# A change to a kernel

A Trainium2 kernel in Tile for eight cores. Each change is traced through the code before it is run; then its result is given, and at the end why.

## The inputs

From the reference program:

~~~python
kernel_name = 'mk_perceiver_d1_seqx_r4_8a0a61'
~~~

The reference program's inputs, by name, type and shape, before any split over the cores:

~~~text
x: bfloat16 [8, 64, 256]
ctx_1024: bfloat16 [8, 1024, 256]
L0_xattn_Wq: bfloat16 [256, 256]
L0_xattn_Wkv: bfloat16 [32, 256]
L0_xattn_Wc: bfloat16 [256, 256]
L0_attn_wq: bfloat16 [1024, 256]
L0_attn_wk: bfloat16 [1024, 256]
L0_attn_wv: bfloat16 [1024, 256]
L0_attn_wo: bfloat16 [256, 1024]
L0_ffn_rW1: bfloat16 [128, 256]
L0_ffn_rb1: bfloat16 [128]
L0_ffn_ln_g: bfloat16 [128]
L0_ffn_ln_b: bfloat16 [128]
L0_ffn_rW2: bfloat16 [8, 128]
L0_ffn_rb2: bfloat16 [8]
L0_ffn_qW: bfloat16 [8, 256, 256]
L0_ffn_qb: bfloat16 [8, 256]
L0_ffn_kW: bfloat16 [8, 256, 256]
L0_ffn_kb: bfloat16 [8, 256]
L0_ffn_vW: bfloat16 [8, 256, 256]
L0_ffn_vb: bfloat16 [8, 256]
L0_ffn_oW: bfloat16 [8, 256, 256]
L0_ffn_ob: bfloat16 [8, 256]
~~~

## The kernel

This version passes the check below.

~~~python
import numpy as np
import ml_dtypes
import concourse.bass as bass
from concourse import mybir
BF = mybir.dt.bfloat16
F32 = mybir.dt.float32
U16 = mybir.dt.uint16
U32 = mybir.dt.uint32
ACT = mybir.ActivationFunctionType
ALU = mybir.AluOpType
AX = mybir.AxisListType
ENG = mybir.EngineType
NEG = -1.0e30
def input_shard_spec():
    b = ("core_a", "core_b", "hbm")
    return {"x": (b, None, None), "ctx_1024": (b, None, None)}
def _consts():
    p = np.arange(128)[:, None]
    k = np.arange(64)
    two = np.arange(2)[None]
    c128 = np.concatenate([np.eye(128), (p // 32) % 2 == two, (p // 16) % 2 == two], axis=1)
    ind = np.zeros((8, 4, 128))
    for i in range(4):
        for a in range(2):
            ind[2 * i + a, i, 64 * a:64 * a + 64] = 1.0
    nm = np.where(k[None] > k[:, None], NEG, 0.0)
    tri = np.concatenate([nm, nm.T], axis=1)
    bf = lambda a: a.astype(ml_dtypes.bfloat16)
    return bf(c128), bf(ind.reshape(8, 512)), bf(tri)
def kernel(tc, ins, outs):
    nc = tc.nc
    out = outs[0]
    c128, cind, ctri = (nc.inline_tensor(a, name=f"kc{i}") for i, a in enumerate(_consts()))
    from contextlib import ExitStack
    with ExitStack() as st:
        wp = st.enter_context(tc.tile_pool(name="w", bufs=1))
        sp = st.enter_context(tc.tile_pool(name="s", bufs=2))
        pp = st.enter_context(tc.tile_pool(name="pp", bufs=2, space=bass.MemoryType.PSUM))
        p1 = st.enter_context(tc.tile_pool(name="p1", bufs=1, space=bass.MemoryType.PSUM))
        nc.scalar.preload_act_table_set("natural_log_exp_and_others")
        HF = (slice(0, 64), slice(64, 128))
        xd = wp.tile([64, 256], BF, name="xd")
        nc.sync.dma_start(out=xd[:], in_=ins["x"][0, :, :])
        cb = wp.tile([128, 132], BF, name="cb")
        nc.scalar.dma_start(out=cb[:], in_=c128[:, :])
        ident = cb[:, 0:128]
        def tload(name, src, rows, cols):
            t = wp.tile([128, cols // 128, rows], BF, name=name)
            nc.sync.dma_start_transpose(out=t[:], in_=src)
            return t
        WqT = tload("WqT", ins["L0_xattn_Wq"][:, :], 256, 256)
        ctxT = tload("ctxT", ins["ctx_1024"][0, :, :], 1024, 256)
        WkvT = tload("WkvT", ins["L0_xattn_Wkv"][:, :], 32, 256)
        WcT = tload("WcT", ins["L0_xattn_Wc"][:, :], 256, 256)
        wkT = tload("wkT", ins["L0_attn_wk"][:, :], 1024, 256)
        wqT = tload("wqT", ins["L0_attn_wq"][:, :], 1024, 256)
        wvT = tload("wvT", ins["L0_attn_wv"][:, :], 1024, 256)
        woT = tload("woT", ins["L0_attn_wo"][:, :], 256, 1024)
        rW1T = tload("rW1T", ins["L0_ffn_rW1"][:, :], 128, 256)
        eT = []
        for h in range(2):
            d = {}
            for n in ("q", "k", "v", "o"):
                d[n] = tload(f"{n}WT{h}", ins[f"L0_ffn_{n}W"][4 * h:4 * h + 4, :, :].rearrange("e o i -> (e o) i"), 1024, 256)
            for g in range(2):
                eT.append({n: t[:, :, 512 * g:512 * g + 512] for n, t in d.items()})
        dz = wp.tile([128, 128], BF, name="dz")
        nc.vector.memset(dz[:], 0.0)
        epst = wp.tile([128, 1], F32, name="epst")
        nc.vector.memset(epst[:], 1e-5)
        indr = wp.tile([128, 4, 128], BF, name="indr")
        nc.gpsimd.memset(indr[:], 0.0)
        Bt = wp.tile([128, 256], BF, name="Bt")
        nc.gpsimd.memset(Bt[:], 0.0)
        Ct = wp.tile([128, 128], BF, name="Ct")
        nc.gpsimd.memset(Ct[:], 0.0)
        iota = wp.tile([128, 512], U16, name="iota")
        nc.gpsimd.iota(iota[:], pattern=[[1, 512]], base=0, channel_multiplier=0)
        for rh in range(2):
            nc.gpsimd.dma_start(out=indr[64 * rh:64 * rh + 8].rearrange("p a b -> p (a b)"), in_=cind[:, :])
        identf = wp.tile([128, 128], F32, name="identf")
        nc.gpsimd.tensor_copy(identf[:], ident)
        nident = wp.tile([128, 128], BF, name="nident")
        nc.gpsimd.tensor_scalar(nident[:], ident, -1.0, None, op0=ALU.mult)
        maskq = wp.tile([128, 2, 64], BF, name="maskq")
        nc.gpsimd.tensor_copy(maskq[:], cb[:, 128:130].unsqueeze(2).to_broadcast([128, 2, 64]))
        mask2 = wp.tile([128, 2, 64], BF, name="mask2")
        nc.gpsimd.tensor_copy(mask2[:], cb[:, 130:132].unsqueeze(2).to_broadcast([128, 2, 64]))
        V2x = wp.tile([128, 2, 16], BF, name="V2x")
        nc.gpsimd.memset(V2x[:], 0.0)
        mpad = []
        for i in range(7):
            t = wp.tile([128, 128], BF, name=f"mpad{i}")
            nc.gpsimd.memset(t[:], 0.0)
            mpad.append(t)
        o32 = wp.tile([128, 32], BF, name="o32")
        nc.gpsimd.memset(o32[:], 0.0)
        for par in range(2):
            nc.gpsimd.memset(o32[HF[par], 16 * par:16 * par + 16], 1.0)
        ones = wp.tile([128, 128], BF, name="ones")
        nc.gpsimd.memset(ones[:], 1.0)
        identd = wp.tile([64, 2, 64], BF, name="identd")
        nc.gpsimd.tensor_copy(identd[:], cb[0:64, 0:64].unsqueeze(1).to_broadcast([64, 2, 64]))
        tri = wp.tile([64, 128], BF, name="tri")
        nc.gpsimd.dma_start(out=tri[:], in_=ctri[:, :])
        for i, n in enumerate(("qb", "kb", "vb", "ob")):
            nc.gpsimd.dma_start(out=Bt[8 * i:8 * i + 8, :], in_=ins[f"L0_ffn_{n}"][:, :])
        for i, n in enumerate(("rb1", "ln_g", "ln_b")):
            nc.gpsimd.dma_start(out=Ct[i:i + 1, :], in_=ins[f"L0_ffn_{n}"][None, :])
        nc.gpsimd.dma_start(out=Ct[3:4, 0:8], in_=ins["L0_ffn_rb2"][None, :])
        nc.gpsimd.dma_start(out=Ct[8:16, :], in_=ins["L0_ffn_rW2"][:, :])
        i8 = wp.tile([64, 8], F32, name="i8")
        nc.gpsimd.tensor_copy(i8[:], iota[0:64, 0:8])
        V2e = []
        for i in range(2):
            t = wp.tile([128, 2, 8, 2, 16], BF, name=f"V2e{i}")
            nc.gpsimd.memset(t[:], 0.0)
            V2e.append(t)
        acc = p1.tile([128, 512], F32, name="acc", tag="acc")
        xs = acc[0:64, 0:256]
        def psum(shape, dt=F32):
            return pp.tile(shape, dt, name="proj", tag="proj")
        def bank(shape, tag, dt=F32):
            return p1.tile(shape, dt, name=f"b{tag}", tag=tag)
        def mm(o, l, r, start=False):
            nc.tensor.matmul(o, l, r, start=start, stop=True, skip_group_check=True)
        def warm(n, start=False):
            for i in range(n):
                mm(acc[:, 256:384], dz[:], dz[:], start=start and i == 0)
        def layernorm(src, n, P):
            stt = sp.tile([P, 6], F32, name="bst")
            nc.vector.bn_stats(out=stt[:], in_=src)
            ag = sp.tile([P, 2], F32, name="bag")
            nc.vector.bn_aggr(out=ag[:], in_=stt[:])
            r = sp.tile([P, 1], F32, name="rstd")
            nc.scalar.activation(r[:], ag[:, 1:2], ACT.Ln, bias=epst[0:P, :])
            nc.scalar.activation(r[:], r[:], ACT.Exp, scale=-0.5)
            y = sp.tile([P, n], BF, name=f"ln{n}")
            nc.vector.tensor_scalar(y[:], src, ag[:, 0:1], r[:, 0:1], op0=ALU.subtract, op1=ALU.mult)
            return y
        def ln_T(src, name, fill):
            y = layernorm(src, 256, 64)
            warm(fill)
            ps = bank([128, 2, 64], "O")
            for c in range(2):
                mm(ps[:, c, :], y[:, c * 128:(c + 1) * 128], ident[0:64, 0:64], start=(c == 0))
            t = wp.tile([128, 2, 64], BF, name=name)
            nc.vector.tensor_copy(t[:], ps[:])
            return t
        def neg_T(mp, ps, eng=None):
            mm(ps, mp[:], nident[:], start=True)
            t = sp.tile([128, 128], BF, name="mT")
            if eng is None:
                nc.vector.tensor_copy(t[:], ps)
            else:
                nc.scalar.copy(t[:], ps)
            return t
        def rows_max(S, mp, n):
            nc.vector.tensor_reduce(mp[:].rearrange("p (b c) -> p b c", b=2)[:, :, 0:n],
                                    S[:, :, 0:64 * n].rearrange("p b (a k) -> p b a k", k=64), axis=AX.X, op=ALU.max)
        def recip(den, shape):
            l = sp.tile(shape, F32, name="lnden")
            nc.scalar.activation(l[:], den, ACT.Ln)
            r = sp.tile(shape, F32, name="rden")
            nc.scalar.activation(r[:], l[:], ACT.Exp, scale=-1.0)
            return r
        order = tc.manual_schedule(engines={ENG.PE})
        order.__enter__()
        warm(44, start=True)
        xT = ln_T(xd[:], "xT1", 0)
        mm(xs, ident[0:64, 0:64], xd[:], start=True)
        qp = psum([128, 2, 64])
        for c in range(2):
            for k in range(2):
                mm(qp[:, c, :], WqT[:, k, c * 128:(c + 1) * 128], xT[:, k, :], start=(c == 0 and k == 0))
        qpT = wp.tile([128, 2, 64], BF, name="qpT")
        nc.vector.tensor_copy(qpT[:], qp[:])
        warm(6)
        sc = bank([128, 2, 512], "A")
        for c in range(2):
            for h in range(2):
                mm(sc[HF[h], 0, :], qpT[:, c, :], ctxT[:, c, h * 512:(h + 1) * 512], start=(c == 0))
        mkv = bank([128, 8, 32], "B")
        for i in range(8):
            for c in range(2):
                mm(mkv[:, i, :], ctxT[:, c, i * 128:(i + 1) * 128], WkvT[:, c, :], start=(i == 0 and c == 0))
        Qx = wp.tile([128, 2, 2, 64], BF, name="Qx")
        nc.gpsimd.tensor_tensor(Qx[:], qpT[:].unsqueeze(2).to_broadcast([128, 2, 2, 64]),
                                maskq[:].unsqueeze(1).to_broadcast([128, 2, 2, 64]), op=ALU.mult)
        mkr = wp.tile([128, 8, 8, 16], BF, name="mkr")
        nc.scalar.copy(mkr[:], mkv[:, :, 0:16].unsqueeze(2).to_broadcast([128, 8, 8, 16]))
        mvs = wp.tile([128, 8, 16], BF, name="mvs")
        nc.scalar.copy(mvs[:], mkv[:, :, 16:32])
        mx8 = sp.tile([128, 8], F32, name="mx8")
        nc.vector.max(out=mx8[:], in_=sc[:, 0, :])
        ix8 = sp.tile([128, 8], U32, name="ix8")
        nc.vector.max_index(out=ix8[:], in_max=mx8[:], in_values=sc[:, 0, :])
        wps = psum([128, 2, 64])
        nc.tensor.transpose(wps[:].rearrange("p a b -> p (a b)"), mx8[:, 0:1].to_broadcast([128, 128]), identf[:])
        w1s = sp.tile([128, 64], F32, name="w1s")
        nc.scalar.copy(w1s[:], wps[:, 1, :])
        ixf = sp.tile([128, 1], F32, name="ixf")
        nc.vector.tensor_copy(ixf[:], ix8[:, 0:1])
        oh = wp.tile([128, 512], BF, name="oh")
        nc.vector.tensor_scalar(oh[:], iota[:], ixf[:, 0:1], None, op0=ALU.is_equal)
        win = wp.tile([128, 2, 64], BF, name="win")
        nc.vector.tensor_tensor(win[:, 0, :], wps[:, 0, :], w1s[:], op=ALU.is_ge)
        nc.vector.tensor_tensor(win[:, 1, :], wps[:, 0, :], w1s[:], op=ALU.is_lt)
        warm(14)
        ohp = bank([128, 4, 128], "O", BF)
        for i in range(4):
            nc.tensor.transpose(ohp[:, i, :], oh[:, i * 128:(i + 1) * 128], ident)
        ohT = wp.tile([128, 4, 128], BF, name="ohT")
        nc.vector.tensor_tensor(ohT[:], ohp[:], win[:].rearrange("p a b -> p (a b)").unsqueeze(1).to_broadcast([128, 4, 128]), op=ALU.mult)
        warm(6)
        mk = psum([128, 64])
        for i in range(8):
            mm(mk[:], mkr[:, i].rearrange("p a b -> p (a b)"), ohT[:, i % 4, HF[i // 4]], start=(i == 0))
        mv = psum([128, 16])
        for i in range(8):
            for par in range(2):
                mm(mv[HF[par], :], ohT[:, i % 4, HF[i // 4]], mvs[:, i, :], start=(i == 0))
        K2x = wp.tile([128, 2, 64], BF, name="K2x")
        nc.vector.tensor_tensor(K2x[:], mk[:].unsqueeze(1).to_broadcast([128, 2, 64]), mask2[:], op=ALU.mult)
        for par in range(2):
            nc.scalar.copy(V2x[HF[par], par, :], mv[HF[par], :])
        S = bank([128, 2, 512], "A")
        for c in range(2):
            for rh in range(2):
                mm(S[:, rh, c * 128:(c + 1) * 128], Qx[HF[rh], c], K2x[HF[rh]], start=(c == 0))
        rows_max(S, mpad[0], 4)
        ST = bank([128, 2, 512], "B")
        for rh in range(2):
            mm(ST[:, rh, 0:256], K2x[HF[rh]], Qx[HF[rh]], start=True)
        warm(8)
        mT = neg_T(mpad[0], S[:, 0, 0:128])
        warm(2)
        for c in range(2):
            for rh in range(2):
                mm(ST[:, rh, c * 128:(c + 1) * 128], indr[HF[rh], c], mT[HF[rh]])
        PT = sp.tile([128, 2, 2, 2, 64], BF, name="PTx")
        nc.scalar.activation(PT[:].rearrange("p r a b c -> p r (a b c)"), ST[:, :, 0:256], ACT.Exp, scale=0.25)
        Sa = bank([128, 2, 512], "A")
        identd_ = identd[:].rearrange("p a b -> p (a b)")
        for a in range(2):
            mm(Sa[:, a, 0:256], identd_, tri[:, 0:64].unsqueeze(1).to_broadcast([64, 4, 64]), start=True)
        warm(4)
        O = bank([128, 2, 256], "O")
        V2xf = V2x[:].rearrange("p a b -> p (a b)")
        for jj in range(4):
            mm(O[32 * jj:32 * jj + 32, 1, 0:128], o32[:], PT[:, jj // 2, :, jj % 2, :], start=True)
        for jj in range(4):
            mm(O[32 * jj:32 * jj + 32, 0, 0:128], V2xf, PT[:, jj // 2, :, jj % 2, :])
        R = recip(O[:, 1, 0:128], [128, 128])
        OTx = wp.tile([128, 2, 64], BF, name="OTx")
        nc.vector.tensor_tensor(OTx[:].rearrange("p a b -> p (a b)"), O[:, 0, 0:128], R[:], op=ALU.mult)
        STa = bank([128, 2, 512], "B")
        for a in range(2):
            mm(STa[:, a, 0:256], identd_, tri[:, 64:128].unsqueeze(1).to_broadcast([64, 4, 64]), start=True)
        warm(6)
        for c in range(2):
            mm(xs, OTx[:, c, :], WcT[:, c, :])
        warm(10)
        xT2 = ln_T(xs, "xT2", 10)
        warm(3)
        kq = []
        for W in (wkT, wqT):
            t = psum([128, 8, 64])
            for j in range(8):
                for k in range(2):
                    mm(t[:, j, :], W[:, k, j * 128:(j + 1) * 128], xT2[:, k, :], start=(j == 0 and k == 0))
            s = wp.tile([128, 8, 64], BF, name="kT" if W is wkT else "qT")
            nc.scalar.copy(s[:, 0:4, :], t[:, 0:4, :])
            nc.vector.tensor_copy(s[:, 4:8, :], t[:, 4:8, :])
            kq.append(s)
        KT, QT = kq
        va = bank([128, 512], "O")
        for k in range(2):
            wv = wvT[:, k, :].rearrange("p (j b a d) -> p j b a d", j=4, b=2, a=2)
            for jp in range(2):
                mm(va[HF[jp], :], xT2[:, k, :], wv[:, :, jp], start=(k == 0))
        for j in range(8):
            jp, jj = j % 2, j // 2
            for a in range(2):
                mm(Sa[HF[jp], a, jj * 64:(jj + 1) * 64], QT[HF[a], j, :], KT[HF[a], j, :])
        rows_max(Sa, mpad[1], 4)
        V2a = wp.tile([128, 4, 2, 64], BF, name="V2a")
        nc.scalar.copy(V2a[:].rearrange("p a b c -> p (a b c)"), va[:])
        for j in range(8):
            jp, jj = j % 2, j // 2
            for a in range(2):
                mm(STa[HF[jp], a, jj * 64:(jj + 1) * 64], KT[HF[a], j, :], QT[HF[a], j, :])
        warm(8)
        mTa = neg_T(mpad[1], Sa[:, 0, 0:128])
        warm(2)
        for jj in range(4):
            for jp in range(2):
                for a in range(2):
                    mm(STa[HF[jp], a, jj * 64:(jj + 1) * 64], ident[HF[a], 64 * a + jj:64 * a + jj + 1].to_broadcast([64, 64]),
                       mTa[HF[a], 64 * jp:64 * jp + 64])
        PTa = sp.tile([128, 2, 4, 64], BF, name="PTa")
        nc.scalar.activation(PTa[:].rearrange("p a b c -> p a (b c)"), STa[:, :, 0:256], ACT.Exp, scale=0.125)
        warm(8)
        Oa = bank([128, 2, 2, 256], "A")
        for a in range(2):
            for jp in range(2):
                mm(Oa[HF[a], jp, 1, :], ones[HF[jp], 0:64], PTa[HF[jp], a].rearrange("p b c -> p (b c)"), start=True)
        for jj in range(4):
            for a in range(2):
                for jp in range(2):
                    mm(Oa[HF[a], jp, 0, jj * 64:(jj + 1) * 64], V2a[HF[jp], jj, a, :], PTa[HF[jp], a, jj, :])
        la = sp.tile([128, 2, 256], F32, name="la")
        Ra = sp.tile([128, 2, 256], F32, name="Ra")
        for jp in range(2):
            nc.scalar.activation(la[:, jp, :], Oa[:, jp, 1, :], ACT.Ln)
        OTa = wp.tile([128, 2, 4, 64], BF, name="OTa")
        for jp in range(2):
            nc.scalar.activation(Ra[:, jp, :], la[:, jp, :], ACT.Exp, scale=-1.0)
            nc.vector.tensor_tensor(OTa[:, jp].rearrange("p b c -> p (b c)"), Oa[:, jp, 0, :], Ra[:, jp, :], op=ALU.mult)
        ctp = psum([128, 128], BF)
        nc.tensor.transpose(ctp[:], Ct[:], ident)
        CT = wp.tile([128, 128], BF, name="CT")
        nc.scalar.copy(CT[:], ctp[:])
        CTf = wp.tile([128, 2], F32, name="CTf")
        nc.scalar.copy(CTf[:], ctp[:, 1:3])
        warm(12)
        for jp in range(2):
            for jj in range(4):
                mm(xs, OTa[:, jp, jj, :], woT[:, 2 * jj + jp, :])
        warm(10)
        xT3 = ln_T(xs, "xT3", 10)
        G = wp.tile([128, 8, 64], F32, name="G")
        rt = bank([128, 512], "O")
        rr = {}
        def router1():
            hp = rt[0:64, 0:128]
            for k in range(2):
                mm(hp, xT3[:, k, :], rW1T[:, k, :], start=(k == 0))
            mm(hp, ident[:, 0:1].to_broadcast([128, 64]), Ct[:])
            rr["hs"] = layernorm(hp, 128, 64)
        def router2():
            mm(rt[:, 128:192], rr["hs"][:], ident[0:64, 0:64], start=True)
            hT = sp.tile([128, 64], BF, name="hT")
            nc.scalar.activation(hT[:], rt[:, 128:192], ACT.Relu, bias=CTf[:, 1:2], scale=CTf[:, 0:1])
            rr["hT"] = hT
        def router3():
            lp = rt[0:64, 192:200]
            mm(lp, rr["hT"][:], CT[:, 8:16], start=True)
            mm(lp, ident[:, 3:4].to_broadcast([128, 64]), Ct[:, 0:8])
            lg = sp.tile([64, 8], F32, name="lg")
            nc.vector.tensor_copy(lg[:], lp)
            l8 = sp.tile([64, 8], F32, name="l8")
            nc.vector.max(out=l8[:], in_=lg[:])
            li = sp.tile([64, 8], U32, name="li")
            nc.vector.max_index(out=li[:], in_max=l8[:], in_values=lg[:])
            lif = sp.tile([64, 8], F32, name="lif")
            nc.vector.tensor_copy(lif[:], li[:])
            dl = sp.tile([64, 1], F32, name="dl")
            nc.vector.tensor_tensor(dl[:], l8[:, 1:2], l8[:, 0:1], op=ALU.subtract)
            w12 = sp.tile([64, 2], F32, name="w12")
            e2 = sp.tile([64, 1], F32, name="e2")
            nc.scalar.activation(e2[:], dl[:], ACT.Exp)
            ed = sp.tile([64, 1], F32, name="ed")
            nc.vector.tensor_scalar(ed[:], e2[:], 1.0, None, op0=ALU.add)
            nc.vector.reciprocal(w12[:, 0:1], ed[:])
            nc.vector.tensor_tensor(w12[:, 1:2], e2[:], w12[:, 0:1], op=ALU.mult)
            ga = sp.tile([64, 8], F32, name="ga")
            nc.vector.tensor_scalar(ga[:], i8[:], lif[:, 0:1], w12[:, 0:1], op0=ALU.is_equal, op1=ALU.mult)
            gb = sp.tile([64, 8], F32, name="gb")
            nc.vector.tensor_scalar(gb[:], i8[:], lif[:, 1:2], w12[:, 1:2], op0=ALU.is_equal, op1=ALU.mult)
            gates = wp.tile([64, 8], BF, name="gates")
            nc.vector.tensor_tensor(gates[:], ga[:], gb[:], op=ALU.add)
            nc.vector.tensor_copy(mpad[6][0:64, 24:32], gates[:])
            GD = wp.tile([64, 8, 64], BF, name="GD")
            nc.vector.tensor_tensor(GD[:], ident[0:64, 0:64].unsqueeze(1).to_broadcast([64, 8, 64]),
                                    gates[:].unsqueeze(2).to_broadcast([64, 8, 64]), op=ALU.mult)
            rr["GD"] = GD
        def router4():
            mm(rt[:, 0:512], ones[0:64, :], rr["GD"][:], start=True)
            nc.scalar.copy(G[:].rearrange("p a b -> p (a b)"), rt[:])
        def outbias():
            gt = psum([128, 128])
            mm(gt[:], mpad[6][:], ident, start=True)
            gT = wp.tile([128, 64], BF, name="gT")
            nc.scalar.copy(gT[:], gt[:, 0:64])
            rr["gT"] = gT
        def outbias2():
            mm(xs, rr["gT"][:], Bt[:])
        P = [dict() for _ in range(4)]
        def projqk(g):
            W = eT[g]
            qk = psum([128, 2, 2, 2, 64])
            first = True
            for ty in range(2):
                for c in range(2):
                    r = ident[:, 8 * ty + 2 * g:8 * ty + 2 * g + 2].unsqueeze(2).to_broadcast([128, 2, 64])
                    mm(qk[:, ty, :, c, :], Bt[:, c * 128:(c + 1) * 128], r, start=first)
                    first = False
            for ty, n in enumerate("qk"):
                for e in range(2):
                    for c in range(2):
                        for k in range(2):
                            mm(qk[:, ty, e, c, :], W[n][:, k, e * 256 + c * 128:e * 256 + (c + 1) * 128], xT3[:, k, :])
            qks = sp.tile([128, 2, 4, 64], BF, name="qks")
            nc.scalar.copy(qks[:].rearrange("p a b c -> p (a b c)"), qk[:].rearrange("p a b c d -> p (a b c d)"))
            Q4 = sp.tile([128, 4, 2, 64], BF, name="Q4")
            nc.vector.tensor_tensor(Q4[:], qks[:, 0].unsqueeze(2).to_broadcast([128, 4, 2, 64]),
                                    maskq[:].unsqueeze(1).to_broadcast([128, 4, 2, 64]), op=ALU.mult)
            K2 = sp.tile([128, 4, 2, 64], BF, name="K2")
            eng = nc.vector if g == 0 else nc.gpsimd
            eng.tensor_tensor(K2[:], qks[:, 1].unsqueeze(2).to_broadcast([128, 4, 2, 64]),
                              mask2[:].unsqueeze(1).to_broadcast([128, 4, 2, 64]), op=ALU.mult)
            P[g].update(Q4=Q4, K2=K2)
        def projv(g):
            W = eT[g]
            v = psum([128, 2, 128])
            Bv = Bt[:].rearrange("p (j a d) -> p j a d", j=8, a=2)
            for e in range(2):
                idx = 16 + 2 * g + e
                wv = [W["v"][:, k, e * 256:(e + 1) * 256].rearrange("p (j a d) -> p j a d", j=8, a=2) for k in range(2)]
                for par in range(2):
                    mm(v[HF[par], e, :], ident[:, idx:idx + 1].to_broadcast([128, 64]), Bv[:, :, par, :], start=(e == 0))
                for k in range(2):
                    for par in range(2):
                        mm(v[HF[par], e, :], xT3[:, k, :], wv[k][:, :, par, :])
            V2 = V2e[g % 2]
            vv = v[:].rearrange("p e (j d) -> p e j d", j=8)
            nc.vector.tensor_copy(V2[HF[0], :, :, 0, :], vv[HF[0]])
            nc.scalar.copy(V2[HF[1], :, :, 1, :], vv[HF[1]])
            P[g]["V2"] = V2
        def scores(g):
            S = bank([128, 2, 512], "A")
            Q4, K2 = P[g]["Q4"], P[g]["K2"]
            for ec in range(4):
                for rh in range(2):
                    mm(S[:, rh, ec * 128:(ec + 1) * 128], Q4[HF[rh], ec], K2[HF[rh], ec], start=(ec == 0))
            rows_max(S, mpad[2 + g], 8)
            P[g]["S"] = S
        def scoresT(g):
            ST = bank([128, 2, 512], "B")
            Q4, K2 = P[g]["Q4"], P[g]["K2"]
            for ec in range(4):
                for rh in range(2):
                    mm(ST[:, rh, ec * 128:(ec + 1) * 128], K2[HF[rh], ec], Q4[HF[rh], ec], start=(ec == 0))
            P[g]["ST"] = ST
        def maxT(g):
            P[g]["mT"] = neg_T(mpad[2 + g], P[g]["S"][:, 0, 0:128], 1)
        def probs(g):
            ST, mT = P[g]["ST"], P[g]["mT"]
            for ec in range(4):
                for rh in range(2):
                    mm(ST[:, rh, ec * 128:(ec + 1) * 128], indr[HF[rh], ec], mT[HF[rh]])
            PT = sp.tile([128, 2, 4, 2, 64], BF, name="PT")
            nc.scalar.activation(PT[:].rearrange("p r a b c -> p (r a b c)"), ST[:].rearrange("p a b -> p (a b)"), ACT.Exp, scale=0.25)
            P[g]["PT"] = PT
        def pv(g):
            V2, PT = P[g]["V2"], P[g]["PT"]
            O = bank([128, 2, 256], "O")
            for jj in range(4):
                mm(O[32 * jj:32 * jj + 32, 1, :], o32[:], PT[:, jj // 2, :, jj % 2, :], start=True)
            for ec in range(4):
                for jj in range(4):
                    mm(O[32 * jj:32 * jj + 32, 0, ec * 64:(ec + 1) * 64],
                       V2[:, ec // 2, (ec % 2) * 4 + jj].rearrange("p a b -> p (a b)"), PT[:, jj // 2, ec, jj % 2, :])
            R = recip(O[:, 1, :], [128, 256])
            RG = sp.tile([128, 2, 2, 64], F32, name="RG")
            eng = nc.gpsimd if g < 3 else nc.vector
            eng.tensor_tensor(RG[:], R[:].rearrange("p (e c q) -> p e c q", e=2, c=2),
                              G[:, 2 * g:2 * g + 2, :].unsqueeze(2).to_broadcast([128, 2, 2, 64]), op=ALU.mult)
            OT = sp.tile([128, 4, 64], BF, name="OT")
            nc.vector.tensor_tensor(OT[:].rearrange("p a b -> p (a b)"), O[:, 0, :], RG[:].rearrange("p a b c -> p (a b c)"), op=ALU.mult)
            P[g]["OT"] = OT
        def outp(g):
            for ec in range(4):
                e, c = ec // 2, ec % 2
                mm(xs, P[g]["OT"][:, ec, :], eT[g]["o"][:, c, e * 256:(e + 1) * 256])
        projqk(0)
        projv(0)
        router1()
        projqk(1)
        scores(0)
        scoresT(0)
        projv(1)
        router2()
        router3()
        maxT(0)
        probs(0)
        scores(1)
        projqk(2)
        router4()
        scoresT(1)
        maxT(1)
        pv(0)
        probs(1)
        scores(2)
        projv(2)
        outbias()
        scoresT(2)
        outp(0)
        maxT(2)
        projqk(3)
        pv(1)
        probs(2)
        scores(3)
        projv(3)
        scoresT(3)
        outbias2()
        outp(1)
        maxT(3)
        pv(2)
        probs(3)
        outp(2)
        pv(3)
        outp(3)
        order.__exit__(None, None, None)
        mine = wp.tile([64, 256], BF, name="mine")
        nc.scalar.copy(mine[:, 0:128], xs[:, 0:128])
        nc.vector.tensor_copy(mine[:, 128:256], xs[:, 128:256])
        every = wp.tile([64, 8, 256], BF, name="every")
        with tc.collective(replica_groups=[list(range(8))], shared_outs=[every[:]], sems=1) as cc:
            (recv,) = cc.sems
            cc.remote_dma_broadcast_einops(every[:], mine[:], remote_sem=recv, repeat="R p f -> S p R f")
            cc.wait_inc(recv, 16, acquire=[every[:]])
        nc.sync.dma_start(out=out[:, :, :].rearrange("r p f -> p r f"), in_=every[:])
~~~

## The check

Each version is built for the chip and then run in the instruction-level simulator with its race detector on. The run must end, and the outputs must be finite and agree with the reference within bounds. A version can fail by a data race, a semaphore race, a deadlock, NaN or inf, wrong values, a read of memory that it has not written, or a refusal by the build. The simulator fills memory that was never written with NaN and refuses most reads of bytes that still belong to an earlier tile. Tile gives a tile its slot at its first write; tiles of one tag take their slots in the order in which the code first writes them, while other ready work may be reordered; a deadlock over slots is found when the kernel is built. The race detector takes semaphore waits and drains, with what follows from them, as order. Queue order serves between TensorE's matmuls and transposes, except in the row-tile case below; on another engine it does not order a compute instruction's write after an earlier compute instruction's read, whatever the distance. It also counts as data races, when nothing orders them, two engines on one PSUM bank and 32-partition quadrant, reads included; two matmuls from different row tiles of one tiling mode into one bank and quadrant; and two Pool instructions in which different Q7 cores both read or both write the same 16 partitions, the cores being counted from each operand's start partition. A wait on an engine's compute instruction covers its earlier compute instructions. Most reads of SBUF or PSUM bytes last written under another tensor's name are refused, padding included.

## Change 1, to the kernel above

~~~diff
--- before.py
+++ after.py
@@ -18,7 +18,7 @@
     p = np.arange(128)[:, None]
     k = np.arange(64)
     two = np.arange(2)[None]
-    c128 = np.concatenate([np.eye(128), (p // 32) % 2 == two, (p // 16) % 2 == two], axis=1)
+    c128 = np.concatenate([(p // 32) % 2 == two, (p // 16) % 2 == two], axis=1)
     ind = np.zeros((8, 4, 128))
     for i in range(4):
         for a in range(2):
@@ -41,19 +41,16 @@
         HF = (slice(0, 64), slice(64, 128))
         xd = wp.tile([64, 256], BF, name="xd")
         nc.sync.dma_start(out=xd[:], in_=ins["x"][0, :, :])
-        cb = wp.tile([128, 132], BF, name="cb")
-        nc.scalar.dma_start(out=cb[:], in_=c128[:, :])
-        ident = cb[:, 0:128]
-        def tload(name, src, rows, cols):
+        def tload(name, src, rows, cols, eng=nc.sync):
             t = wp.tile([128, cols // 128, rows], BF, name=name)
-            nc.sync.dma_start_transpose(out=t[:], in_=src)
+            eng.dma_start_transpose(out=t[:], in_=src)
             return t
-        WqT = tload("WqT", ins["L0_xattn_Wq"][:, :], 256, 256)
         ctxT = tload("ctxT", ins["ctx_1024"][0, :, :], 1024, 256)
+        WqT = tload("WqT", ins["L0_xattn_Wq"][:, :], 256, 256, nc.scalar)
         WkvT = tload("WkvT", ins["L0_xattn_Wkv"][:, :], 32, 256)
         WcT = tload("WcT", ins["L0_xattn_Wc"][:, :], 256, 256)
+        wqT = tload("wqT", ins["L0_attn_wq"][:, :], 1024, 256)
         wkT = tload("wkT", ins["L0_attn_wk"][:, :], 1024, 256)
-        wqT = tload("wqT", ins["L0_attn_wq"][:, :], 1024, 256)
         wvT = tload("wvT", ins["L0_attn_wv"][:, :], 1024, 256)
         woT = tload("woT", ins["L0_attn_wo"][:, :], 256, 1024)
         rW1T = tload("rW1T", ins["L0_ffn_rW1"][:, :], 128, 256)
@@ -68,24 +65,31 @@
         nc.vector.memset(dz[:], 0.0)
         epst = wp.tile([128, 1], F32, name="epst")
         nc.vector.memset(epst[:], 1e-5)
+        identt = wp.tile([128, 128], BF, name="ident")
+        nc.gpsimd.memset(identt[:], 1.0)
+        nc.gpsimd.affine_select(identt[:], identt[:], pattern=[[-1, 128]], compare_op=ALU.is_equal, fill=0.0,
+                                base=0, channel_multiplier=1)
+        ident = identt[:]
+        cb = wp.tile([128, 4], BF, name="cb")
+        nc.gpsimd.dma_start(out=cb[:], in_=c128[:, :])
         indr = wp.tile([128, 4, 128], BF, name="indr")
         nc.gpsimd.memset(indr[:], 0.0)
+        for rh in range(2):
+            nc.gpsimd.dma_start(out=indr[64 * rh:64 * rh + 8].rearrange("p a b -> p (a b)"), in_=cind[:, :])
+        iota = wp.tile([128, 512], U16, name="iota")
+        nc.gpsimd.iota(iota[:], pattern=[[1, 512]], base=0, channel_multiplier=0)
+        identf = wp.tile([128, 128], F32, name="identf")
+        nc.gpsimd.tensor_copy(identf[:], ident)
+        maskq = wp.tile([128, 2, 64], BF, name="maskq")
+        nc.gpsimd.tensor_copy(maskq[:], cb[:, 0:2].unsqueeze(2).to_broadcast([128, 2, 64]))
+        mask2 = wp.tile([128, 2, 64], BF, name="mask2")
+        nc.gpsimd.tensor_copy(mask2[:], cb[:, 2:4].unsqueeze(2).to_broadcast([128, 2, 64]))
+        nident = wp.tile([128, 128], BF, name="nident")
+        nc.gpsimd.tensor_scalar(nident[:], ident, -1.0, None, op0=ALU.mult)
         Bt = wp.tile([128, 256], BF, name="Bt")
         nc.gpsimd.memset(Bt[:], 0.0)
         Ct = wp.tile([128, 128], BF, name="Ct")
         nc.gpsimd.memset(Ct[:], 0.0)
-        iota = wp.tile([128, 512], U16, name="iota")
-        nc.gpsimd.iota(iota[:], pattern=[[1, 512]], base=0, channel_multiplier=0)
-        for rh in range(2):
-            nc.gpsimd.dma_start(out=indr[64 * rh:64 * rh + 8].rearrange("p a b -> p (a b)"), in_=cind[:, :])
-        identf = wp.tile([128, 128], F32, name="identf")
-        nc.gpsimd.tensor_copy(identf[:], ident)
-        nident = wp.tile([128, 128], BF, name="nident")
-        nc.gpsimd.tensor_scalar(nident[:], ident, -1.0, None, op0=ALU.mult)
-        maskq = wp.tile([128, 2, 64], BF, name="maskq")
-        nc.gpsimd.tensor_copy(maskq[:], cb[:, 128:130].unsqueeze(2).to_broadcast([128, 2, 64]))
-        mask2 = wp.tile([128, 2, 64], BF, name="mask2")
-        nc.gpsimd.tensor_copy(mask2[:], cb[:, 130:132].unsqueeze(2).to_broadcast([128, 2, 64]))
         V2x = wp.tile([128, 2, 16], BF, name="V2x")
         nc.gpsimd.memset(V2x[:], 0.0)
         mpad = []
@@ -100,7 +104,7 @@
         ones = wp.tile([128, 128], BF, name="ones")
         nc.gpsimd.memset(ones[:], 1.0)
         identd = wp.tile([64, 2, 64], BF, name="identd")
-        nc.gpsimd.tensor_copy(identd[:], cb[0:64, 0:64].unsqueeze(1).to_broadcast([64, 2, 64]))
+        nc.gpsimd.tensor_copy(identd[:], identt[0:64, 0:64].unsqueeze(1).to_broadcast([64, 2, 64]))
         tri = wp.tile([64, 128], BF, name="tri")
         nc.gpsimd.dma_start(out=tri[:], in_=ctri[:, :])
         for i, n in enumerate(("qb", "kb", "vb", "ob")):
@@ -124,9 +128,9 @@
             return p1.tile(shape, dt, name=f"b{tag}", tag=tag)
         def mm(o, l, r, start=False):
             nc.tensor.matmul(o, l, r, start=start, stop=True, skip_group_check=True)
-        def warm(n, start=False):
+        def fill(n, dst):
             for i in range(n):
-                mm(acc[:, 256:384], dz[:], dz[:], start=start and i == 0)
+                mm(dst, dz[:], dz[:], start=True)
         def layernorm(src, n, P):
             stt = sp.tile([P, 6], F32, name="bst")
             nc.vector.bn_stats(out=stt[:], in_=src)
@@ -138,9 +142,9 @@
             y = sp.tile([P, n], BF, name=f"ln{n}")
             nc.vector.tensor_scalar(y[:], src, ag[:, 0:1], r[:, 0:1], op0=ALU.subtract, op1=ALU.mult)
             return y
-        def ln_T(src, name, fill):
+        def ln_T(src, name, n=0, dst=None):
             y = layernorm(src, 256, 64)
-            warm(fill)
+            fill(n, dst)
             ps = bank([128, 2, 64], "O")
             for c in range(2):
                 mm(ps[:, c, :], y[:, c * 128:(c + 1) * 128], ident[0:64, 0:64], start=(c == 0))
@@ -166,17 +170,22 @@
             return r
         order = tc.manual_schedule(engines={ENG.PE})
         order.__enter__()
-        warm(44, start=True)
-        xT = ln_T(xd[:], "xT1", 0)
+        mm(acc[:, 256:384], dz[:], dz[:], start=True)
+        qp = psum([128, 2, 64])
+        qpf = qp[:].rearrange("p a b -> p (a b)")
+        xT = ln_T(xd[:], "xT1", 29, qpf)
         mm(xs, ident[0:64, 0:64], xd[:], start=True)
-        qp = psum([128, 2, 64])
+        fill(6, qpf)
         for c in range(2):
             for k in range(2):
                 mm(qp[:, c, :], WqT[:, k, c * 128:(c + 1) * 128], xT[:, k, :], start=(c == 0 and k == 0))
         qpT = wp.tile([128, 2, 64], BF, name="qpT")
         nc.vector.tensor_copy(qpT[:], qp[:])
-        warm(6)
+        Qx = wp.tile([128, 2, 2, 64], BF, name="Qx")
+        nc.vector.tensor_tensor(Qx[:], qpT[:].unsqueeze(2).to_broadcast([128, 2, 2, 64]),
+                                maskq[:].unsqueeze(1).to_broadcast([128, 2, 2, 64]), op=ALU.mult)
         sc = bank([128, 2, 512], "A")
+        fill(4, sc[:, 0, 0:128])
         for c in range(2):
             for h in range(2):
                 mm(sc[HF[h], 0, :], qpT[:, c, :], ctxT[:, c, h * 512:(h + 1) * 512], start=(c == 0))
@@ -184,9 +193,6 @@
         for i in range(8):
             for c in range(2):
                 mm(mkv[:, i, :], ctxT[:, c, i * 128:(i + 1) * 128], WkvT[:, c, :], start=(i == 0 and c == 0))
-        Qx = wp.tile([128, 2, 2, 64], BF, name="Qx")
-        nc.gpsimd.tensor_tensor(Qx[:], qpT[:].unsqueeze(2).to_broadcast([128, 2, 2, 64]),
-                                maskq[:].unsqueeze(1).to_broadcast([128, 2, 2, 64]), op=ALU.mult)
         mkr = wp.tile([128, 8, 8, 16], BF, name="mkr")
         nc.scalar.copy(mkr[:], mkv[:, :, 0:16].unsqueeze(2).to_broadcast([128, 8, 8, 16]))
         mvs = wp.tile([128, 8, 16], BF, name="mvs")
@@ -196,6 +202,7 @@
         ix8 = sp.tile([128, 8], U32, name="ix8")
         nc.vector.max_index(out=ix8[:], in_max=mx8[:], in_values=sc[:, 0, :])
         wps = psum([128, 2, 64])
+        fill(6, wps[:].rearrange("p a b -> p (a b)"))
         nc.tensor.transpose(wps[:].rearrange("p a b -> p (a b)"), mx8[:, 0:1].to_broadcast([128, 128]), identf[:])
         w1s = sp.tile([128, 64], F32, name="w1s")
         nc.scalar.copy(w1s[:], wps[:, 1, :])
@@ -206,22 +213,22 @@
         win = wp.tile([128, 2, 64], BF, name="win")
         nc.vector.tensor_tensor(win[:, 0, :], wps[:, 0, :], w1s[:], op=ALU.is_ge)
         nc.vector.tensor_tensor(win[:, 1, :], wps[:, 0, :], w1s[:], op=ALU.is_lt)
-        warm(14)
+        mk = psum([128, 128])
+        fill(10, mk[:])
         ohp = bank([128, 4, 128], "O", BF)
         for i in range(4):
             nc.tensor.transpose(ohp[:, i, :], oh[:, i * 128:(i + 1) * 128], ident)
         ohT = wp.tile([128, 4, 128], BF, name="ohT")
         nc.vector.tensor_tensor(ohT[:], ohp[:], win[:].rearrange("p a b -> p (a b)").unsqueeze(1).to_broadcast([128, 4, 128]), op=ALU.mult)
-        warm(6)
-        mk = psum([128, 64])
+        fill(7, mk[:])
         for i in range(8):
-            mm(mk[:], mkr[:, i].rearrange("p a b -> p (a b)"), ohT[:, i % 4, HF[i // 4]], start=(i == 0))
+            mm(mk[:, 0:64], mkr[:, i].rearrange("p a b -> p (a b)"), ohT[:, i % 4, HF[i // 4]], start=(i == 0))
         mv = psum([128, 16])
         for i in range(8):
             for par in range(2):
                 mm(mv[HF[par], :], ohT[:, i % 4, HF[i // 4]], mvs[:, i, :], start=(i == 0))
         K2x = wp.tile([128, 2, 64], BF, name="K2x")
-        nc.vector.tensor_tensor(K2x[:], mk[:].unsqueeze(1).to_broadcast([128, 2, 64]), mask2[:], op=ALU.mult)
+        nc.vector.tensor_tensor(K2x[:], mk[:, 0:64].unsqueeze(1).to_broadcast([128, 2, 64]), mask2[:], op=ALU.mult)
         for par in range(2):
             nc.scalar.copy(V2x[HF[par], par, :], mv[HF[par], :])
         S = bank([128, 2, 512], "A")
@@ -232,9 +239,10 @@
         ST = bank([128, 2, 512], "B")
         for rh in range(2):
             mm(ST[:, rh, 0:256], K2x[HF[rh]], Qx[HF[rh]], start=True)
-        warm(8)
+        O = bank([128, 2, 256], "O")
+        fill(9, O[:, 0, 0:128])
         mT = neg_T(mpad[0], S[:, 0, 0:128])
-        warm(2)
+        fill(4, O[:, 0, 0:128])
         for c in range(2):
             for rh in range(2):
                 mm(ST[:, rh, c * 128:(c + 1) * 128], indr[HF[rh], c], mT[HF[rh]])
@@ -244,8 +252,7 @@
         identd_ = identd[:].rearrange("p a b -> p (a b)")
         for a in range(2):
             mm(Sa[:, a, 0:256], identd_, tri[:, 0:64].unsqueeze(1).to_broadcast([64, 4, 64]), start=True)
-        warm(4)
-        O = bank([128, 2, 256], "O")
+        fill(6, O[:, 0, 0:128])
         V2xf = V2x[:].rearrange("p a b -> p (a b)")
         for jj in range(4):
             mm(O[32 * jj:32 * jj + 32, 1, 0:128], o32[:], PT[:, jj // 2, :, jj % 2, :], start=True)
@@ -257,23 +264,26 @@
         STa = bank([128, 2, 512], "B")
         for a in range(2):
             mm(STa[:, a, 0:256], identd_, tri[:, 64:128].unsqueeze(1).to_broadcast([64, 4, 64]), start=True)
-        warm(6)
+        tq = psum([128, 8, 64])
+        tqf = tq[:, 0:2, :].rearrange("p a b -> p (a b)")
+        fill(11, tqf)
         for c in range(2):
             mm(xs, OTx[:, c, :], WcT[:, c, :])
-        warm(10)
-        xT2 = ln_T(xs, "xT2", 10)
-        warm(3)
+        xT2 = ln_T(xs, "xT2", 26, tqf)
+        fill(4, tqf)
         kq = []
-        for W in (wkT, wqT):
-            t = psum([128, 8, 64])
+        for W in (wqT, wkT):
+            t = tq if W is wqT else psum([128, 8, 64])
             for j in range(8):
                 for k in range(2):
                     mm(t[:, j, :], W[:, k, j * 128:(j + 1) * 128], xT2[:, k, :], start=(j == 0 and k == 0))
             s = wp.tile([128, 8, 64], BF, name="kT" if W is wkT else "qT")
-            nc.scalar.copy(s[:, 0:4, :], t[:, 0:4, :])
-            nc.vector.tensor_copy(s[:, 4:8, :], t[:, 4:8, :])
+            if W is wqT:
+                nc.vector.tensor_copy(s[:], t[:])
+            else:
+                nc.scalar.copy(s[:], t[:])
             kq.append(s)
-        KT, QT = kq
+        QT, KT = kq
         va = bank([128, 512], "O")
         for k in range(2):
             wv = wvT[:, k, :].rearrange("p (j b a d) -> p j b a d", j=4, b=2, a=2)
@@ -290,9 +300,10 @@
             jp, jj = j % 2, j // 2
             for a in range(2):
                 mm(STa[HF[jp], a, jj * 64:(jj + 1) * 64], KT[HF[a], j, :], QT[HF[a], j, :])
-        warm(8)
+        w = psum([128, 128])
+        fill(9, w[:])
         mTa = neg_T(mpad[1], Sa[:, 0, 0:128])
-        warm(2)
+        fill(5, w[:])
         for jj in range(4):
             for jp in range(2):
                 for a in range(2):
@@ -300,7 +311,7 @@
                        mTa[HF[a], 64 * jp:64 * jp + 64])
         PTa = sp.tile([128, 2, 4, 64], BF, name="PTa")
         nc.scalar.activation(PTa[:].rearrange("p a b c -> p a (b c)"), STa[:, :, 0:256], ACT.Exp, scale=0.125)
-        warm(8)
+        fill(8, w[:])
         Oa = bank([128, 2, 2, 256], "A")
         for a in range(2):
             for jp in range(2):
@@ -323,29 +334,40 @@
         nc.scalar.copy(CT[:], ctp[:])
         CTf = wp.tile([128, 2], F32, name="CTf")
         nc.scalar.copy(CTf[:], ctp[:, 1:3])
-        warm(12)
+        fill(14, w[:])
         for jp in range(2):
             for jj in range(4):
                 mm(xs, OTa[:, jp, jj, :], woT[:, 2 * jj + jp, :])
-        warm(10)
-        xT3 = ln_T(xs, "xT3", 10)
+        def projbias(g):
+            qk = psum([128, 2, 2, 2, 64])
+            first = True
+            for ty in range(2):
+                for c in range(2):
+                    r = ident[:, 8 * ty + 2 * g:8 * ty + 2 * g + 2].unsqueeze(2).to_broadcast([128, 2, 64])
+                    mm(qk[:, ty, :, c, :], Bt[:, c * 128:(c + 1) * 128], r, start=first)
+                    first = False
+            P[g]["qk"] = qk
+        P = [dict() for _ in range(4)]
+        projbias(0)
+        fill(20, w[:])
+        xT3 = ln_T(xs, "xT3")
+        fill(3, w[:])
         G = wp.tile([128, 8, 64], F32, name="G")
-        rt = bank([128, 512], "O")
         rr = {}
         def router1():
-            hp = rt[0:64, 0:128]
+            hp = acc[0:64, 256:384]
             for k in range(2):
-                mm(hp, xT3[:, k, :], rW1T[:, k, :], start=(k == 0))
+                mm(hp, xT3[:, k, :], rW1T[:, k, :])
             mm(hp, ident[:, 0:1].to_broadcast([128, 64]), Ct[:])
             rr["hs"] = layernorm(hp, 128, 64)
         def router2():
-            mm(rt[:, 128:192], rr["hs"][:], ident[0:64, 0:64], start=True)
+            mm(acc[:, 384:448], rr["hs"][:], ident[0:64, 0:64])
             hT = sp.tile([128, 64], BF, name="hT")
-            nc.scalar.activation(hT[:], rt[:, 128:192], ACT.Relu, bias=CTf[:, 1:2], scale=CTf[:, 0:1])
+            nc.scalar.activation(hT[:], acc[:, 384:448], ACT.Relu, bias=CTf[:, 1:2], scale=CTf[:, 0:1])
             rr["hT"] = hT
         def router3():
-            lp = rt[0:64, 192:200]
-            mm(lp, rr["hT"][:], CT[:, 8:16], start=True)
+            lp = acc[0:64, 448:456]
+            mm(lp, rr["hT"][:], CT[:, 8:16])
             mm(lp, ident[:, 3:4].to_broadcast([128, 64]), Ct[:, 0:8])
             lg = sp.tile([64, 8], F32, name="lg")
             nc.vector.tensor_copy(lg[:], lp)
@@ -376,8 +398,9 @@
                                     gates[:].unsqueeze(2).to_broadcast([64, 8, 64]), op=ALU.mult)
             rr["GD"] = GD
         def router4():
-            mm(rt[:, 0:512], ones[0:64, :], rr["GD"][:], start=True)
-            nc.scalar.copy(G[:].rearrange("p a b -> p (a b)"), rt[:])
+            Gp = psum([128, 8, 64])
+            mm(Gp[:], ones[0:64, :], rr["GD"][:], start=True)
+            nc.scalar.copy(G[:], Gp[:])
         def outbias():
             gt = psum([128, 128])
             mm(gt[:], mpad[6][:], ident, start=True)
@@ -386,23 +409,24 @@
             rr["gT"] = gT
         def outbias2():
             mm(xs, rr["gT"][:], Bt[:])
-        P = [dict() for _ in range(4)]
         def projqk(g):
             W = eT[g]
-            qk = psum([128, 2, 2, 2, 64])
-            first = True
-            for ty in range(2):
-                for c in range(2):
-                    r = ident[:, 8 * ty + 2 * g:8 * ty + 2 * g + 2].unsqueeze(2).to_broadcast([128, 2, 64])
-                    mm(qk[:, ty, :, c, :], Bt[:, c * 128:(c + 1) * 128], r, start=first)
-                    first = False
+            if g:
+                projbias(g)
+            qk = P[g]["qk"]
             for ty, n in enumerate("qk"):
                 for e in range(2):
                     for c in range(2):
                         for k in range(2):
                             mm(qk[:, ty, e, c, :], W[n][:, k, e * 256 + c * 128:e * 256 + (c + 1) * 128], xT3[:, k, :])
             qks = sp.tile([128, 2, 4, 64], BF, name="qks")
-            nc.scalar.copy(qks[:].rearrange("p a b c -> p (a b c)"), qk[:].rearrange("p a b c d -> p (a b c d)"))
+            qkf = qk[:].rearrange("p a b c d -> p a (b c d)")
+            qksf = qks[:].rearrange("p a b c -> p a (b c)")
+            if g:
+                nc.scalar.copy(qksf, qkf)
+            else:
+                for ty in range(2):
+                    nc.scalar.copy(qksf[:, ty], qkf[:, ty])
             Q4 = sp.tile([128, 4, 2, 64], BF, name="Q4")
             nc.vector.tensor_tensor(Q4[:], qks[:, 0].unsqueeze(2).to_broadcast([128, 4, 2, 64]),
                                     maskq[:].unsqueeze(1).to_broadcast([128, 4, 2, 64]), op=ALU.mult)
@@ -425,8 +449,8 @@
                         mm(v[HF[par], e, :], xT3[:, k, :], wv[k][:, :, par, :])
             V2 = V2e[g % 2]
             vv = v[:].rearrange("p e (j d) -> p e j d", j=8)
-            nc.vector.tensor_copy(V2[HF[0], :, :, 0, :], vv[HF[0]])
-            nc.scalar.copy(V2[HF[1], :, :, 1, :], vv[HF[1]])
+            for par in range(2):
+                nc.vector.tensor_copy(V2[HF[par], :, :, par, :], vv[HF[par]])
             P[g]["V2"] = V2
         def scores(g):
             S = bank([128, 2, 512], "A")
@@ -474,48 +498,47 @@
             for ec in range(4):
                 e, c = ec // 2, ec % 2
                 mm(xs, P[g]["OT"][:, ec, :], eT[g]["o"][:, c, e * 256:(e + 1) * 256])
+        router1()
         projqk(0)
         projv(0)
-        router1()
         projqk(1)
+        router2()
         scores(0)
         scoresT(0)
+        router3()
         projv(1)
-        router2()
-        router3()
         maxT(0)
         probs(0)
         scores(1)
         projqk(2)
+        scoresT(1)
+        pv(0)
         router4()
-        scoresT(1)
         maxT(1)
-        pv(0)
         probs(1)
         scores(2)
         projv(2)
+        scoresT(2)
+        pv(1)
+        projqk(3)
         outbias()
-        scoresT(2)
         outp(0)
         maxT(2)
-        projqk(3)
-        pv(1)
         probs(2)
         scores(3)
         projv(3)
+        outbias2()
         scoresT(3)
-        outbias2()
+        pv(2)
         outp(1)
         maxT(3)
-        pv(2)
         probs(3)
+        pv(3)
         outp(2)
-        pv(3)
         outp(3)
         order.__exit__(None, None, None)
         mine = wp.tile([64, 256], BF, name="mine")
-        nc.scalar.copy(mine[:, 0:128], xs[:, 0:128])
-        nc.vector.tensor_copy(mine[:, 128:256], xs[:, 128:256])
+        nc.scalar.copy(mine[:], xs)
         every = wp.tile([64, 8, 256], BF, name="every")
         with tc.collective(replica_groups=[list(range(8))], shared_outs=[every[:]], sems=1) as cc:
             (recv,) = cc.sems
~~~

### Trace

1. Hunks in order.
 - `c128` shrinks to [128, 4], the two masks only.
 - `tload` gains `eng`; `WqT` goes to the scalar queue and `cb` leaves it; `wqT` and `wkT` swap.
 - `identt` is made by `memset` and `affine_select`; `cb` becomes [128, 4]; the Pool setup is reordered; `identd` reads `identt`.
 - `warm` on `acc` becomes `fill(n, dst)` with `start=True`; `ln_T` takes `n, dst`.
 - `qp`, `sc`, `wps`, `mk`, `O`, `tq` and a new tile `w` receive fills; `mk` widens to [128, 128]; `Qx` moves to VectorE.
 - q and k copies go to one engine each; `kq` order flips.
 - `projbias` is split out, with `projbias(0)` before `xT3`; `rt` goes, and the router uses `acc` columns 256:456; `router4` uses a `proj` tile `Gp`.
 - `qks` is copied in two parts for g = 0; `V2` is written by VectorE alone.
 - The call sequence at the end changes; `mine` is one ScalarE copy.

2. Identity and masks. `affine_select` with base 0, multiplier 1 and pattern [-1, 128] gives p - i; `is_equal` keeps the 1.0 at p = i and fills 0.0 elsewhere. `cb[:, 0:2]` and `cb[:, 2:4]` are the former columns 128:130 and 130:132. `cb` is loaded before `maskq` and `mask2`, and `identt` is written before `identf`, `nident` and `identd`. All these names have a writer in front of their first reader.

3. Transposes on two queues. Do `WqT` on scalar and `ctxT` on sync corrupt each other? The Trainium skill's DMA page says that two transposing streams in flight together can do so silently. Here Tile itself serializes transposing DMAs on different streams, so the two are ordered.

4. Slots of `proj` (two banks). First writes: `qp`, `wps`, `mk`, `mv`, `tq`, the k tile, `w`, `ctp`, `qk0`, `v0`, `qk1`, `v1`, `qk2`, `Gp`, `v2`, `qk3`, `gt`, `v3`. First trips: `mk` needs `qp` gone, which `qpT` and its copy allow. Middle: `w` lives until `fill(3, w[:])`; `ctp` comes and goes beside it, ending with the `CT` and `CTf` copies; `qk0` then takes the bank of `ctp`. `v0` takes the bank of `w` after its last fill. Last: `v3` needs `qk3`, which `qks` has read. No third tile is live at once, so the tag gives no cycle. Banks in all: 1 (`acc`) + 2 (A) + 2 (B) + 1 (O) + 2 = 8.

5. Fills and bits. Can a fill's set bits spoil a later sum? `qp`, `mk` and `tq` each have a real matmul with `start` first, which clears the bank on the written quadrants. In `O`, each of the four `o32` matmuls has `start=True` on its quadrant and so clears columns 0:128 of that quadrant before `V2xf` writes there. `sc[HF[h]]` starts per half. The fill values are zeros in any case.

6. Router in `acc`. The first `mm(acc[:, 256:384], ..., start=True)` clears bits on all four quadrants. `mm(xs, ..., start=True)` then clears quadrants 0 and 1. Router1 writes `acc[0:64, 256:384]` with clear bits: k = 0 overwrites, k = 1 adds, the bias adds. Router2 writes columns 384:448 and router3 448:456, never written before, bits clear, so the first matmul overwrites. None of these uses `start`, so the `xs` partial sum keeps its bits. The readers are `layernorm`, the Relu and `lg`; same-bank pairs of two engines within a tensor are serialized by Tile.

7. New row-tile pairs in one bank? `hs` (K = 64) starts at partition 0, as does the first `xs` matmul; the rest of the `acc` work has K = 128. No matmul from rows 64:128 writes `acc`.

8. Final sequence, tags A, B and O. `scoresT(1)` follows `probs(0)`, `scoresT(2)` follows `probs(1)`, `scoresT(3)` follows `probs(2)`; B is free each time. `scores(g+1)` follows `maxT(g)`; A is free. OT has two slots: `pv(2)` follows `outp(0)`, and `pv(3)` follows `outp(1)`. `projv(2)` overwrites `V2e[0]` after `pv(0)`, `projv(3)` overwrites `V2e[1]` after `pv(1)`.

9. `G` in the same sequence. Who writes `G` before its first reader? The only writer is `nc.scalar.copy(G[:], Gp[:])` in `router4`. The reader is in `pv(g)`, which the diff leaves untouched: `eng.tensor_tensor(RG[:], R[:]..., G[:, 2 * g:2 * g + 2, :]..., op=ALU.mult)`. Before the change the calls were `router4()`, `scoresT(1)`, `maxT(1)`, `pv(0)`. After it they are `projqk(2)`, `scoresT(1)`, `pv(0)`, `router4()`, `maxT(1)`.

10. Following `pv(0)`: `R` comes from `recip`, then Pool computes `RG` with `G[:, 0:2, :]`. `G` is a `wp` tile with no memset and no earlier write, since `wp.tile([128, 8, 64], F32, name="G")` only names it. Dependencies come from the access history in traced order, so the read of `RG` has no producer to wait for, and the write in `router4` becomes a write after that read. Could the scheduler move `router4` in front? No: that dependency runs the other way, and PE order is manual besides. The later trips, `pv(1)` to `pv(3)`, follow `router4` and read written gates; only g = 0 is hit, with columns 0:2 × 64 on all 128 partitions.

11. Remaining places. `gates` reach `mpad[6]` in `router3`, before `outbias`. `gT` precedes `outbias2`. `CT` and `CTf` precede the router. `P` is bound before `projbias(0)` is called. `mine` reads `xs` after `outp(3)`. These agree with their readers.

12. Weighing. Slots, bits, transposes and tags hold. The read of `G` in `pv(0)` ahead of its only write is certain on every schedule. The tile has no bytes written under its name, so the likeliest form is a refusal of the read as never written; NaN reaching `OT` and then `xs` would be the other face of the same fault, and a builder stop over a tile with no slot at its first read is a smaller possibility. The forecast is a failure by an unwritten read.

Verdict before the run: it reads memory that it has not written, or goes out of bounds (chance of passing: 2 in 100).

### Result

The version read memory that it had not written, or went out of bounds.

~~~text
concourse.bass_interp.WorkerFailure: Worker process crashed during simulation: 1 (exit code 1), 2 (exit code 1), 3 (exit code 1), 4 (exit code 1), 5 (exit code 1), 6 (exit code 1), 7 (exit code 1), 8 (exit code 1)
Worker 1 raised RuntimeError: Attempt to read data for sbuf tensor G_716 (id: 93) accessed memory that's uninitialized
(The other workers' errors are in this exception's `raised`, and on stderr.)
~~~

## Trying a fix

Steps 9 and 10 found it: the uninitialized sbuf tensor `G_716` is the tile `G`, which `pv(0)` reads for `RG` before its only writer, the copy in `router4()`. The repair moves `router4()` directly in front of `pv(0)`, keeping the `proj` order.

~~~diff
--- before.py
+++ after.py
@@ -513,6 +513,6 @@
         projqk(2)
         scoresT(1)
+        router4()
         pv(0)
-        router4()
         maxT(1)
         probs(1)
~~~

All of `G` is now written before `pv(0)` reads it, so the read has a producer to wait for. `GD` comes from `router3()`, already called. `Gp` still follows `qk2` and precedes `v2`, so the two `proj` banks see the same order, and PSUM stays at 8 banks. No dependency cycle appears. What remains is a race or wrong value in the later sequence that the early stop hid; the traced slots and bits make that unlikely. Chance of passing: 88 in 100.

The patched version passed the check.

The run confirms that calling `router4()` before `pv(0)` is enough for the check; the patched version was not run on a chip. The patch cures the fault, since the read of `G` now has a producer. It gives up one part of the change, the PE order in which the matmuls of `pv(0)` precede that of `router4()`. In front of `scoresT(1)`, still after `projqk(2)`, the code shows another place for `router4()`.

## Why change 1 failed

Tile orders a read after the writes traced before it, so a write traced later cannot feed it; it is only ordered after the read. In the passing kernel the multiplication into `RG` was protected by `router4()` standing before `pv(0)`.

A chip would be harmed (not run): Pool would multiply by whatever bytes lay in `G`, so the contribution of experts 0 and 1 would not carry their gates, with nothing in the code to raise an error.

The trace in hindsight. Steps 9 and 10 decided it, and they hold: they compared the old and new positions of `router4()` and `pv(0)` and showed that no dependency could bring the copy forward. The first result settles step 12's open choice between an unwritten read, NaN and a builder stop: the build succeeded and the read was refused in simulation. The patched version's pass fits the closures on slots, `acc` bits, queues and tags in steps 3 to 8, in the simulator only; the repair leaves those lines and the first-write order of each tag as they are.

To carry over. When a call list is reordered, find for each tile that a moved or overtaken function reads the writes that fill the bytes it reads, and check that the code still makes them before that read.
